# A change to a kernel

A Trainium2 kernel in raw Bass. Each change is traced through the code before it is run; then its result is given, and at the end why.

## The inputs

From the reference program:

~~~python
kernel_name = 'mk_rec_standalone_d1_rec_r8_88d6e7'
~~~

The reference program's inputs, by name, type and shape:

~~~text
r_visual: float32 [2048, 256]
r_user_id: int32 [2048]
r_hour: int32 [2048]
r_scale: float32 [2048, 1]
r_gender: int32 [2048]
r_age: int32 [2048]
r_attribute: int32 [2048]
L0_rec_user_emb: float32 [125000, 64]
L0_rec_hour_emb: float32 [24, 64]
L0_rec_gender_emb: float32 [2, 64]
L0_rec_age_emb: float32 [8, 64]
L0_rec_attr_emb: float32 [40, 64]
L0_rec_visu_w: float32 [64, 256]
L0_rec_visu_b: float32 [64]
L0_rec_fm_w: float32 [2, 125074]
L0_rec_fm_b: float32 [2]
L0_rec_w1: float32 [512, 384]
L0_rec_b1: float32 [512]
L0_rec_w2: float32 [512, 512]
L0_rec_b2: float32 [512]
L0_rec_w3: float32 [2, 512]
L0_rec_b3: float32 [2]
~~~

## The kernel

This version passes the check below. Parts that the changes do not touch are left out, as marked.

~~~python
import concourse.bass as bass
from concourse import mybir
from contextlib import ExitStack
P = 128
ROWS = 2048
GROUP = 256
TILES_PER_GROUP = GROUP // P
GROUPS = ROWS // GROUP
TILES = ROWS // P
EMB = 64
VIS = 256
HIDDEN = 512
HALF = HIDDEN // 2
KT = HIDDEN // P
FIELD_SIZES = (24, 2, 8, 40)
LOOKUP = sum(FIELD_SIZES)
BIAS_ROWS = 2
ROWS_A = LOOKUP + BIAS_ROWS
ROWS_B = LOOKUP - FIELD_SIZES[0]
USERS = 125000
VOCAB = USERS + LOOKUP
FM_COLS = 2 * EMB + 4
TAIL = TILES - 2 * TILES_PER_GROUP
ALONE = TILES - 2
FOLD_COLS = 2 * P
EARLY_COLS = FOLD_COLS + 3
VISW_COLS = 2 * EMB + 1
ADDED_TILES = 2
def rec_program(nc, visual, user_ids, lookup_inputs, scale_cols, user_emb, fm_user, hidden1_w, fold_w,
                early_in_dram, visu_w, identity, bias1, lookup_tables, w2, out_rows, out):
    fp32 = mybir.dt.float32
    fp32r = mybir.dt.float32r
    bf16 = mybir.dt.bfloat16
    i32 = mybir.dt.int32
    ALU = mybir.AluOpType
    ACT = mybir.ActivationFunctionType
    AX = mybir.AxisListType.X
    ctx = ExitStack()
    with ctx:
        def sb(name, shape, dt=fp32):
            return ctx.enter_context(nc.sbuf_tensor(name, shape, dt))
        def pb(name, shape, dt=fp32):
            return ctx.enter_context(nc.psum_tensor(name, shape, dt))
        def sem(name):
            return ctx.enter_context(nc.semaphore(name))
        def r(ap):
            return ap.bitcast(fp32r)
        ids = sb("ids", [P, TILES], i32)
        lookup_in = sb("lookup_in", [P, GROUPS, 2, GROUP], i32)
# ... lines 50 to 63 left out
        tab = sb("tab", [ROWS_A, FM_COLS])
        w2_raw = sb("w2_raw", [P, KT, HIDDEN])
        out_b = sb("out_b", [P, 3, HIDDEN])
        b2_b = out_b[:, 0, :]
        w3_b = out_b[:, 1:3, :]
        warm = sb("warm", [P, HIDDEN], bf16)
        visw_both = sb("visw_both", [P, 2, P])
        visw_lo = visw_both[:, :, 0:EMB]
        visw_hi = visw_both[:, :, EMB:P]
        w1_hi = sb("w1_hi", [P, HIDDEN])
        w1_lo = sb("w1_lo", [P, HIDDEN])
        w2_hi = sb("w2_hi", [P, KT, HIDDEN])
        w2_lo = sb("w2_lo", [P, KT, HIDDEN])
# ... lines 77 to 96 left out
        h_hi = sb("h_hi", [P, 2, KT, GROUP])
# ... lines 98 to 105 left out
        sum_sq = sb("sum_sq", [P, TILES])
        user_norm = sb("user_norm", [P, TILES])
        scale2 = sb("scale2", [P, TILES])
        norms = sb("norms", [P, 4, TILES])
        base_lin = sb("base_lin", [P, TILES, 2])
        base = sb("base", [P, TILES, 2])
        hidden2 = sb("hidden2", [P, ADDED_TILES, HIDDEN])
        dot_sink = sb("dot_sink", [P, 4, 2, HIDDEN])
        mlp = sb("mlp", [P, TILES, 2])
        half_dots = sb("half_dots", [P, 2])
        last_base = sb("last_base", [P, 2])
        logits = sb("logits", [P, ALONE, 2])
        top = sb("top", [P, ALONE])
# ... lines 119 to 128 left out
        ps_l2 = [pb(f"ps_l2_{j}", [P, HIDDEN]) for j in range(4)]
# ... lines 130 to 136 left out
        lookups_in = [sem(f"lookups_in{g}") for g in range(GROUPS)]
        visual_in = [sem(f"visual_in{g}") for g in range(GROUPS)]
        w1_in = sem("w1_in")
        w2_in = [sem(f"w2_in{k}") for k in range(KT)]
        out_rows_in = sem("out_rows_in")
        scale_c_in = sem("scale_c_in")
        user_in = [sem(f"user_in{g}") for g in range(GROUPS)]
        fm_rows_in = sem("fm_rows_in")
        out_done = sem("out_done")
        dve_step = sem("dve_step")
        act_step = sem("act_step")
        emb_idx_ready = sem("emb_idx_ready")
        fm_idx_ready = sem("fm_idx_ready")
        tables_tanh = sem("tables_tanh")
# ... lines 151 to 155 left out
        w2_hi_done = [sem(f"w2_hi_done{k}") for k in range(KT)]
        w2_lo_done = [sem(f"w2_lo_done{k}") for k in range(KT)]
        tab_hi_done = sem("tab_hi_done")
        tab_lo_done = sem("tab_lo_done")
        warm_zeroed = sem("warm_zeroed")
        bias_zeroed = sem("bias_zeroed")
        fold_marked = sem("fold_marked")
        fold_seeded = sem("fold_seeded")
        dots_done = sem("dots_done")
        scale_rounded = sem("scale_rounded")
        scale_merged = sem("scale_merged")
        hots_ready = sem("hots_ready")
        plain_ready = sem("plain_ready")
# ... lines 169 to 188 left out
        l2_seeded = sem("l2_seeded")
# ... lines 190 to 204 left out
        def tiles(g):
            return slice(g * TILES_PER_GROUP, (g + 1) * TILES_PER_GROUP)
        def codes(g):
            return lookup_in[:, g, 0, :]
        def scales(g):
            return lookup_in[:, g, 1, :].bitcast(fp32)
        def fold_bank(half):
            return (ps_fm, ps_l2[2])[half][:, 0:HALF]
        def xa_bank(g):
            return ps_xa
        def inputs_of(g):
            return xa_bank(g)[:, GROUP:2 * GROUP]
        def first_bank(m):
            return ps_h[m][:, 0, :] if m < 2 else ps_fm[:, (m - 2) * GROUP:(m - 1) * GROUP]
        def first_part(n):
            return (ps_h[n][:, 0, :], slice(n, n + 1)) if n < 2 else (ps_fm[:], slice(2, 4))
        def last_half(half):
            return ps_l2[(3, 0)[half]][:, half * HALF:(half + 1) * HALF]
        block = ctx.enter_context(nc.Block())
        @block.sync
        def _(sp):
            def group_in(g):
                sp.dma_start(vis_in[:, g], visual[:, g]).then_inc(visual_in[g], 16)
                sp.dma_start(lookup_in[:, g], lookup_inputs[:, g]).then_inc(lookups_in[g], 16)
            def w2_chunk(k):
                sp.dma_start(w2_raw[:, k, :], w2[:, k, :]).then_inc(w2_in[k], 16)
            sp.dma_start(ids[:], user_ids).then_inc(ids_in, 16)
            sp.dma_start(early[:], early_in_dram).then_inc(early_in, 16)
            sp.dma_start(fold_w_sb[:], fold_w).then_inc(fold_in, 16)
            sp.dma_start(visw_in[:], visu_w).then_inc(visw_in_done, 16)
            group_in(0)
            sp.dma_start(w1_raw[:], hidden1_w).then_inc(w1_in, 16)
            sp.dma_start(ident[:], identity).then_inc(ident_in, 16)
            sp.dma_start(vis_in[:, 1], visual[:, 1]).then_inc(visual_in[1], 16)
            w2_chunk(0)
            w2_chunk(1)
            w2_chunk(2)
            w2_chunk(3)
            sp.dma_start(lookup_in[:, 1], lookup_inputs[:, 1]).then_inc(lookups_in[1], 16)
            sp.dma_start(tab[:, 0:2 * EMB + 2], lookup_tables).then_inc(tab_in, 16)
            sp.dma_start(scale_c[:], scale_cols).then_inc(scale_c_in, 16)
            sp.dma_start(out_b[:], out_rows.rearrange("(a j) n -> a j n", a=1)
                         .to_broadcast([P, 3, HIDDEN])).then_inc(out_rows_in, 16)
            for g in range(2, GROUPS):
                group_in(g)
            sp.wait_ge(probs_done, 3)
            sp.dma_start(out, probs[:]).then_inc(out_done, 16)
            sp.wait_ge(out_done, 16)
        @block.gpsimd
        def _(pool):
            def gather_users(lo, hi):
                for t in range(lo, hi):
                    nc.gpsimd.indirect_dma_start(
                        out=user_rows[:, t, :], out_offset=None, in_=user_emb,
                        in_offset=bass.IndirectOffsetOnAxis(ap=emb_idx[:, t:t + 1], axis=0),
                    ).then_inc(user_in[t // TILES_PER_GROUP], 16)
            nc.gpsimd.memset(fold_bias[:], 0.0).then_inc(bias_zeroed, 1)
            pool.wait_ge(emb_idx_ready, 1)
            gather_users(0, 4)
            pool.wait_ge(w2_in[KT - 1], 16)
            gather_users(4, TILES)
            pool.wait_ge(fm_idx_ready, 1)
            for t in range(TILES):
                nc.gpsimd.indirect_dma_start(
                    out=fm_rows[:, t, :], out_offset=None, in_=fm_user,
                    in_offset=bass.IndirectOffsetOnAxis(ap=fm_idx[:, t:t + 1], axis=0),
                ).then_inc(fm_rows_in, 16)
            for g in range(GROUPS):
                pool.wait_ge(user_in[g], 16 * TILES_PER_GROUP)
            pool.wait_ge(fm_taken, GROUPS - 2)
            nc.gpsimd.tensor_tensor(out=fm_total[:, 0:TAIL, :], in0=fm_sum[:, 0:TAIL, :],
                                    in1=user_rows[:, 0:TAIL, :], op=ALU.add).then_inc(totals_ready, 1)
            pool.wait_ge(totals_ready, 1)
            nc.gpsimd.tensor_tensor(out=fm_sq[:, 0:TAIL, :], in0=fm_total[:, 0:TAIL, :],
                                    in1=fm_total[:, 0:TAIL, :], op=ALU.mult).then_inc(squares_ready, 1)
            for g in range(GROUPS - 2, GROUPS):
                pool.wait_ge(fm_taken, g + 1)
                nc.gpsimd.tensor_tensor(out=fm_total[:, tiles(g), :], in0=fm_sum[:, tiles(g), :],
                                        in1=user_rows[:, tiles(g), :], op=ALU.add).then_inc(totals_ready, 1)
            both = lambda x: x.rearrange("p (t a) -> p t a", a=1).to_broadcast([P, ALONE, 2])
            pool.wait_ge(dots_done, ALONE)
            pool.wait_ge(base_done, 1)
            nc.gpsimd.tensor_tensor(out=logits[:], in0=mlp[:, 0:ALONE, :], in1=base[:, 0:ALONE, :],
                                    op=ALU.add).then_inc(early_logits, 1)
            pool.wait_ge(early_top, 1)
            nc.gpsimd.tensor_tensor(out=shifted[:], in0=logits[:], in1=both(top[:]),
                                    op=ALU.subtract).then_inc(logits_shifted, 1)
            pool.wait_ge(exp_done, 1)
            nc.gpsimd.tensor_tensor(out=denom[:, 0:ALONE], in0=expd[:, 0:ALONE, 0], in1=expd[:, 0:ALONE, 1],
                                    op=ALU.add).then_inc(early_sums, 1)
            pool.wait_ge(early_inv, 1)
            nc.gpsimd.tensor_tensor(out=probs[:, 0:ALONE, :], in0=expd[:, 0:ALONE, :], in1=both(inv[:, 0:ALONE]),
                                    op=ALU.mult).then_inc(probs_done, 1)
        @block.scalar
        def _(act):
            def round_scale(g, parity):
                act.wait_ge(lookups_in[g], 16)
                if g >= 2:
                    act.wait_ge(scale_merged, g - 1)
                nc.scalar.activation(scale_signed[:, parity, :].bitcast(fp32r), scales(g), ACT.Copy,
                                     scale=sign_of).then_inc(scale_rounded, 1)
            def visual_hi(g, parity):
                act.wait_ge(visual_in[g], 16)
                nc.scalar.activation(r(vis_hi[:, parity, :, :]), vis_in[:, g], ACT.Copy).then_inc(vis_hi_done, 1)
            def projection_rest(g):
                act.wait_ge(vis_ready, g + 1)
                if g >= 1:
                    act.wait_ge(vis_summed, g)
                nc.scalar.activation(vis_rest[EMB:P, :], xa_bank(g)[0:EMB, 0:GROUP],
                                     ACT.Copy).then_inc(vis_rest_done, 1)
            def inputs_hi(g, parity):
                act.wait_ge(xa_ready, g + 1)
                act.wait_ge(vis_summed, g + 1)
                nc.scalar.activation(r(xa_hi[:, parity, :]), inputs_of(g), ACT.Identity,
                                     bias=visb).then_inc(xa_hi_done, 1)
            def fm_scale(g, parity):
                act.wait_ge(fm_ready, g + 1)
                ps = ps_fm[:, 0:TILES_PER_GROUP * FM_COLS].rearrange("p (t c) -> p t c", c=FM_COLS)
                nc.scalar.activation(fm_small[:, tiles(g), :], ps[:, :, 2 * EMB:FM_COLS], ACT.Copy)
                for t in range(TILES_PER_GROUP):
                    tile = g * TILES_PER_GROUP + t
                    last = nc.scalar.activation(face_scaled[:, parity, t, :], ps[:, t, EMB:2 * EMB], ACT.Copy,
                                                scale=scale_c[:, tile:tile + 1])
                last.then_inc(fm_face_done, 1)
            def user_norms(g):
                act.wait_ge(user_in[g], 16 * TILES_PER_GROUP)
                for t in range(g * TILES_PER_GROUP, (g + 1) * TILES_PER_GROUP):
                    last = nc.scalar.activation(norm_out[:, t, :], user_rows[:, t, :], ACT.Square,
                                                accum_out=user_norm[:, t:t + 1])
                last.then_inc(user_norm_done, 1)
            def total_norms(g):
                act.wait_ge(totals_ready, g - (GROUPS - 2) + 2)
                for t in range(g * TILES_PER_GROUP, (g + 1) * TILES_PER_GROUP):
                    last = nc.scalar.activation(total_out[:, t - TAIL, :], fm_total[:, t, :], ACT.Square,
                                                accum_out=sum_sq[:, t:t + 1])
                last.then_inc(sum_sq_done, 1)
            def hidden_hi(g, parity, j):
                act.wait_ge(h_ready, (g - 1) * 2 + j + 1)
                nc.scalar.activation(r(h_hi[:, parity, 2 * j:2 * j + 2, :]), ps_h[j][:],
                                     ACT.Relu).then_inc(h_hi_done, 1)
            def first_hi(n):
                bank, ks = first_part(n)
                act.wait_ge(first_ready, n + 1)
                nc.scalar.activation(r(h_hi[:, 0, ks, :]).rearrange("p k r -> p (k r)"), bank,
                                     ACT.Relu).then_inc(first_hi_done, 1)
            def seed(tile):
                if tile >= 4:
                    act.wait_ge(dots_done, tile - 3)
                elif tile == 2:
                    act.wait_ge(fold_lo_done, 2)
                nc.scalar.activation(ps_l2[tile % 4][:], b2_b, ACT.Copy).then_inc(l2_seeded, 1)
            def fold_half_hi(half):
                act.wait_ge(fold_done, half + 1)
                hc = slice(half * HALF, (half + 1) * HALF)
                nc.scalar.activation(r(fold_hi[:, hc]), fold_bank(half), ACT.Copy).then_inc(fold_hi_done, 1)
            def w2_split(k):
                act.wait_ge(w2_in[k], 16)
                nc.scalar.activation(r(w2_hi[:, k, :]), w2_raw[:, k, :], ACT.Copy).then_inc(w2_hi_done[k], 1)
            act.wait_ge(bias_zeroed, 1)
            nc.scalar.dma_start(fold_bias[LOOKUP:LOOKUP + 1, :], bias1).then_inc(bias_in, 16)
            act.wait_ge(early_in, 16)
            nc.scalar.activation(fold_t[EMB:P, 0, :], fold_t[EMB:P, 0, :], ACT.Tanh)
            nc.scalar.activation(fold_t[:, 1, :], fold_t[:, 1, :], ACT.Tanh).then_inc(tables_tanh, 1)
            act.wait_ge(visw_in_done, 16)
            nc.scalar.activation(r(visw_hi), visw, ACT.Copy).then_inc(visw_hi_done, 1)
            fold_half_hi(0)
            visual_hi(0, 0)
            round_scale(0, 0)
            fold_half_hi(1)
            projection_rest(0)
            act.wait_ge(w1_in, 16)
            nc.scalar.activation(r(w1_hi[:]), w1_raw[:], ACT.Copy).then_inc(w1_hi_done, 1)
            inputs_hi(0, 0)
            visual_hi(1, 1)
            first_hi(0)
            w2_split(0)
            first_hi(1)
            w2_split(1)
            first_hi(2)
            w2_split(2)
            w2_split(3)
            projection_rest(1)
            round_scale(1, 1)
            inputs_hi(1, 1)
            visual_hi(2, 0)
            act.wait_ge(tab_in, 16)
            nc.scalar.activation(tab[:, EMB:2 * EMB], tab[:, EMB:2 * EMB], ACT.Tanh).then_inc(act_step, 1)
            act.wait_ge(act_step, 1)
            nc.scalar.activation(norm_sink[:, 0, :], tab[:, 0:EMB], ACT.Square,
                                 accum_out=tab[:, 2 * EMB + 2:2 * EMB + 3])
            nc.scalar.activation(norm_sink[:, 1, :], tab[:, EMB:2 * EMB], ACT.Square,
                                 accum_out=tab[:, 2 * EMB + 3:2 * EMB + 4]).then_inc(act_step, 1)
            act.wait_ge(act_step, 2)
            nc.scalar.activation(r(tab_hi[:]), tab[:], ACT.Copy).then_inc(tab_hi_done, 1)
            act.wait_ge(out_rows_in, 16)
            seed(2)
            seed(3)
# ... lines 402 to 404 left out
            round_scale(2, 0)
            act.wait_ge(scale_c_in, 16)
            fm_scale(0, 0)
            seed(4)
# ... lines 409 to 439 left out
        def _(dve):
            linked = [0]
            def link(ins):
                linked[0] += 1
                ins.then_inc(dve_step, 1)
                dve.wait_ge(dve_step, linked[0])
            def merge_scale(g, parity):
                dve.wait_ge(scale_rounded, g + 1)
                nc.vector.scalar_tensor_tensor(out=scale_part[:, parity, :], in0=scales(g), scalar=rest_of,
                                               in1=scale_signed[:, parity, :], op0=ALU.mult,
                                               op1=ALU.add).then_inc(scale_merged, 1)
            def plain_hot(g, parity):
                nc.vector.tensor_scalar(r(hot[:, parity, :]), codes(g)[0:ROWS_A, :], code_of[0:ROWS_A, :], None,
                                        ALU.is_equal).then_inc(plain_ready, 1)
            def scaled_hot(g, parity):
                dve.wait_ge(scale_merged, g + 1)
                nc.vector.scalar_tensor_tensor(out=r(hot_scaled[:, parity, :]), in0=codes(g), scalar=code_of,
                                               in1=scale_part[:, parity, :], op0=ALU.is_equal,
                                               op1=ALU.mult).then_inc(hots_ready, 1)
            def make_hots(g, parity):
                merge_scale(g, parity)
                plain_hot(g, parity)
                scaled_hot(g, parity)
            def visual_lo(g, parity):
                dve.wait_ge(vis_hi_done, g + 1)
                nc.vector.tensor_tensor(r(vis_lo[:, parity, :, :]), vis_in[:, g], vis_hi[:, parity, :, :],
                                        ALU.subtract).then_inc(vis_lo_done, 1)
            def sum_projection(g):
                dve.wait_ge(vis_rest_done, g + 1)
                nc.vector.tensor_tensor(out=inputs_of(g)[EMB:P, :], in0=xa_bank(g)[EMB:P, 0:GROUP],
                                        in1=vis_rest[EMB:P, :], op=ALU.add).then_inc(vis_summed, 1)
            def inputs_lo(g, parity):
                dve.wait_ge(xa_hi_done, g + 1)
                nc.vector.scalar_tensor_tensor(out=r(xa_lo[:, parity, :]), in0=inputs_of(g), scalar=visb,
                                               in1=xa_hi[:, parity, :], op0=ALU.add,
                                               op1=ALU.subtract).then_inc(xa_lo_done, 1)
            def hidden_lo(g, parity, j):
                dve.wait_ge(h_hi_done, (g - 1) * 2 + j + 1)
                nc.vector.scalar_tensor_tensor(out=r(h_lo[:, parity, 2 * j:2 * j + 2, :]), in0=ps_h[j][:],
                                               scalar=0.0, in1=h_hi[:, parity, 2 * j:2 * j + 2, :],
                                               op0=ALU.max, op1=ALU.subtract).then_inc(h_lo_done, 1)
            def first_lo(n):
                bank, ks = first_part(n)
                dve.wait_ge(first_hi_done, n + 1)
                nc.vector.scalar_tensor_tensor(out=r(h_lo[:, 0, ks, :]).rearrange("p k r -> p (k r)"), in0=bank,
                                               scalar=0.0, in1=h_hi[:, 0, ks, :].rearrange("p k r -> p (k r)"),
                                               op0=ALU.max, op1=ALU.subtract).then_inc(first_lo_done, 1)
            def fm_take(g, parity):
                dve.wait_ge(fm_face_done, g + 1)
                ps = ps_fm[:, 0:TILES_PER_GROUP * FM_COLS].rearrange("p (t c) -> p t c", c=FM_COLS)
                nc.vector.tensor_tensor(out=fm_sum[:, tiles(g), :], in0=ps[:, :, 0:EMB],
                                        in1=face_scaled[:, parity, :, :], op=ALU.add).then_inc(fm_taken, 1)
            def output_dots(tile):
                dve.wait_ge(l2_ready, tile + 1)
                rows = ps_l2[tile % 4][:]
                if tile < ADDED_TILES:
                    link(nc.vector.tensor_tensor(out=hidden2[:, tile, :], in0=rows, in1=b2_b, op=ALU.add))
                    rows = hidden2[:, tile, :]
                for j in range(2):
                    last = nc.vector.scalar_tensor_tensor(
                        out=dot_sink[:, tile % 4, j, :], in0=rows, scalar=0.0, in1=w3_b[:, j, :],
                        op0=ALU.max, op1=ALU.mult, accum_out=mlp[:, tile, j:j + 1])
                last.then_inc(dots_done, 1)
            def fold_half_lo(half):
                dve.wait_ge(fold_hi_done, half + 1)
                hc = slice(half * HALF, (half + 1) * HALF)
                nc.vector.tensor_tensor(r(fold_lo[:, hc]), fold_bank(half), fold_hi[:, hc],
                                        ALU.subtract).then_inc(fold_lo_done, 1)
            def w2_rest(k):
                dve.wait_ge(w2_hi_done[k], 1)
                nc.vector.tensor_tensor(r(w2_lo[:, k, :]), w2_raw[:, k, :], w2_hi[:, k, :],
                                        ALU.subtract).then_inc(w2_lo_done[k], 1)
            nc.vector.memset(warm[:], 0.0).then_inc(warm_zeroed, 1)
            dve.wait_ge(ids_in, 16)
            for n, (size, idx, ready) in enumerate(((USERS, emb_idx, emb_idx_ready), (VOCAB, fm_idx, fm_idx_ready))):
                link(nc.vector.tensor_scalar(id_neg[:, n, :], ids[:], 0.0, float(size), ALU.is_lt, ALU.mult))
                link(nc.vector.tensor_tensor(id_wrap[:, n, :], id_neg[:, n, :], ids[:], ALU.add))
                nc.vector.tensor_scalar(idx[:], id_wrap[:, n, :], 0.0, float(size - 1), ALU.max,
                                        ALU.min).then_inc(ready, 1)
            dve.wait_ge(fold_marked, 1)
            dve.wait_ge(bias_in, 16)
            for half in range(2):
                nc.vector.tensor_copy(out=fold_bank(half),
                                      in_=fold_bias[:, half * HALF:(half + 1) * HALF]).then_inc(fold_seeded, 1)
            dve.wait_ge(visw_hi_done, 1)
            nc.vector.tensor_tensor(r(visw_lo), visw, visw_hi,
                                    ALU.subtract).then_inc(visw_lo_done, 1)
            fold_half_lo(0)
            visual_lo(0, 0)
            merge_scale(0, 0)
            scaled_hot(0, 0)
            fold_half_lo(1)
            sum_projection(0)
            dve.wait_ge(w1_hi_done, 1)
            nc.vector.tensor_tensor(r(w1_lo[:]), w1_raw[:], w1_hi[:], ALU.subtract).then_inc(w1_lo_done, 1)
            inputs_lo(0, 0)
            visual_lo(1, 1)
            first_lo(0)
            first_lo(1)
            w2_rest(0)
            first_lo(2)
            w2_rest(1)
            w2_rest(2)
            w2_rest(3)
            sum_projection(1)
            plain_hot(0, 0)
            make_hots(1, 1)
            inputs_lo(1, 1)
            visual_lo(2, 0)
            dve.wait_ge(tab_hi_done, 1)
            nc.vector.tensor_tensor(r(tab_lo[:]), tab[:], tab_hi[:], ALU.subtract).then_inc(tab_lo_done, 1)
            dve.wait_ge(out_rows_in, 16)
            output_dots(0)
# ... lines 553 to 597 left out
            def alone_shift(n, added):
                link(nc.vector.scalar_tensor_tensor(out=negated[:, n, :], in0=mlp[:, ALONE + n, :], scalar=-1.0,
                                                    in1=added, op0=ALU.mult, op1=ALU.subtract))
                nc.vector.tensor_tensor(lowest[:, n:n + 1], negated[:, n, 0:1], negated[:, n, 1:2],
                                        ALU.min).then_inc(alone_low, 1)
            def alone_probs(n):
                dve.wait_ge(alone_exp, n + 1)
                link(nc.vector.reciprocal(inv[:, ALONE + n:ALONE + n + 1], denom[:, ALONE + n:ALONE + n + 1]))
                nc.vector.tensor_scalar(probs[:, ALONE + n, :], expd[:, ALONE + n, :],
                                        inv[:, ALONE + n:ALONE + n + 1], None,
                                        ALU.mult).then_inc(probs_done, 1)
# ... lines 609 to 613 left out
            for half in range(2):
                hc = slice(half * HALF, (half + 1) * HALF)
                if half:
# ... lines 617 to 619 left out
                    link(nc.vector.tensor_tensor(last_base[:], base[:, TILES - 1, :], half_dots[:], ALU.add))
                dve.wait_ge(l2_ready, TILES - 1 + half + 1)
                for j in range(2):
                    last = nc.vector.scalar_tensor_tensor(
# ... lines 624 to 632 left out
        def _(pe):
            def project(g, parity):
                passes = [(x, k) for x in (vis_hi, vis_lo) for k in range(2)]
                for n, (x, k) in enumerate(passes):
                    if n == 0:
                        pe.wait_ge(vis_hi_done, g + 1)
                    elif n == 2:
                        pe.wait_ge(vis_lo_done, g + 1)
                    last = nc.tensor.matmul(xa_bank(g)[:, 0:GROUP], r(visw_both[:, k, :]), r(x[:, parity, k, :]),
                                            start=(n == 0), stop=(n == len(passes) - 1))
                last.then_inc(vis_ready, 1)
            def transpose_users(g):
                pe.wait_ge(user_in[g], 16 * TILES_PER_GROUP)
                pe.wait_ge(vis_rest_done, g + 1)
                for t in range(TILES_PER_GROUP):
                    last = nc.tensor.matmul(inputs_of(g)[0:EMB, t * P:(t + 1) * P],
                                            user_rows[:, g * TILES_PER_GROUP + t, :], ident[:],
                                            start=True, stop=True, is_transpose=True)
                last.then_inc(xa_ready, 1)
            def layer1_tables(m, parity, start=True):
                o = ps_h[m // 2][:, m % 2, :]
                mc = slice(m * P, (m + 1) * P)
                nc.tensor.matmul(o, r(fold_hi[:, mc]), r(hot_scaled[:, parity, :]), start=start, stop=False)
                nc.tensor.matmul(o, r(fold_lo[0:ROWS_A, mc]), r(hot_scaled[0:ROWS_A, parity, :]),
                                 start=False, stop=False)
            def layer1_hi(m, parity):
                o = ps_h[m // 2][:, m % 2, :]
                mc = slice(m * P, (m + 1) * P)
                nc.tensor.matmul(o, r(w1_hi[:, mc]), r(xa_hi[:, parity, :]), start=False, stop=False)
                nc.tensor.matmul(o, r(w1_lo[:, mc]), r(xa_hi[:, parity, :]), start=False, stop=False)
            def layer1_lo(m, parity, stop=True):
                last = nc.tensor.matmul(ps_h[m // 2][:, m % 2, :], r(w1_hi[:, m * P:(m + 1) * P]),
                                        r(xa_lo[:, parity, :]), start=False, stop=stop)
                if m % 2 == 1:
                    last.then_inc(h_ready, 1)
            def layer1(g, parity):
                pe.wait_ge(hots_ready, g + 1)
                pe.wait_ge(xa_lo_done, g + 1)
                for m in range(KT):
                    layer1_tables(m, parity)
                    layer1_hi(m, parity)
                    layer1_lo(m, parity)
            def lookups(g, parity):
                pe.wait_ge(plain_ready, g + 1)
                if g >= 1:
                    pe.wait_ge(fm_taken, g)
                for t in range(TILES_PER_GROUP):
                    o = ps_fm[:, t * FM_COLS:(t + 1) * FM_COLS]
                    h = r(hot[:, parity, t * P:(t + 1) * P])
                    nc.tensor.matmul(o, h, r(tab_hi[:]), start=True, stop=False)
                    last = nc.tensor.matmul(o, h, r(tab_lo[:]), start=False, stop=True)
                last.then_inc(fm_ready, 1)
            def layer2(g, parity, t, users=None):
                tile = 2 * g + t
                if tile >= ADDED_TILES:
                    pe.wait_ge(l2_seeded, tile - ADDED_TILES + 1)
                o = ps_l2[tile % 4][:]
                tc = slice(t * P, (t + 1) * P)
                for k in range(KT):
                    if t == 0 and k % 2 == 0:
                        pe.wait_ge(h_lo_done, (g - 1) * 2 + k // 2 + 1)
                    hi = r(h_hi[:, parity, k, tc])
                    nc.tensor.matmul(o, hi, r(w2_hi[:, k, :]), start=(k == 0 and tile < ADDED_TILES), stop=False,
                                     skip_group_check=True)
                    nc.tensor.matmul(o, hi, r(w2_lo[:, k, :]), start=False, stop=False, skip_group_check=True)
                    last = nc.tensor.matmul(o, r(h_lo[:, parity, k, tc]), r(w2_hi[:, k, :]), start=False,
                                            stop=(k == KT - 1), skip_group_check=True)
                    if k == 0 and users is not None:
                        transpose_users(users)
                last.then_inc(l2_ready, 1)
            def first_layer2():
                for k in range(KT):
                    pe.wait_ge(first_lo_done, min(k, 2) + 1)
                    pe.wait_ge(w2_hi_done[k], 1)
                    for t in range(TILES_PER_GROUP):
                        tc = slice(t * P, (t + 1) * P)
                        nc.tensor.matmul(ps_l2[t][:], r(h_hi[:, 0, k, tc]), r(w2_hi[:, k, :]), start=(k == 0),
                                         stop=False)
                        nc.tensor.matmul(ps_l2[t][:], r(h_lo[:, 0, k, tc]), r(w2_hi[:, k, :]), start=False,
                                         stop=False)
                for k in range(KT):
                    pe.wait_ge(w2_lo_done[k], 1)
                    for t in range(TILES_PER_GROUP):
                        last = nc.tensor.matmul(ps_l2[t][:], r(h_hi[:, 0, k, t * P:(t + 1) * P]), r(w2_lo[:, k, :]),
                                                start=False, stop=(k == KT - 1))
                        if k == KT - 1:
                            last.then_inc(l2_ready, 1)
                    if k == 0:
                        transpose_users(1)
            def last_layer2(half):
                pe.wait_ge(l2_seeded, TILES - ADDED_TILES + half)
                hc = slice(half * HALF, (half + 1) * HALF)
                tc = slice(P, 2 * P)
                o = last_half(half)
                for k in range(KT):
                    hi = r(h_hi[:, 1, k, tc])
                    nc.tensor.matmul(o, hi, r(w2_hi[:, k, hc]), start=False, stop=False, skip_group_check=True)
                    nc.tensor.matmul(o, hi, r(w2_lo[:, k, hc]), start=False, stop=False, skip_group_check=True)
                    last = nc.tensor.matmul(o, r(h_lo[:, 1, k, tc]), r(w2_hi[:, k, hc]), start=False,
                                            stop=(k == KT - 1), skip_group_check=True)
                last.then_inc(l2_ready, 1)
            def keep_warm(count, bank):
                for _ in range(count):
                    last = nc.tensor.matmul(bank, warm[:, 0:P], warm[:], start=True, stop=True)
                return last
            pe.wait_ge(warm_zeroed, 1)
            keep_warm(1, ps_fm[:])
            keep_warm(1, ps_l2[2][:]).then_inc(fold_marked, 1)
            keep_warm(8, ps_l2[3][:])
            pe.wait_ge(fold_seeded, 2)
            pe.wait_ge(tables_tanh, 1)
            pe.wait_ge(fold_in, 16)
            for half in range(2):
                hc = slice(half * HALF, (half + 1) * HALF)
                for n in range(2):
                    last = nc.tensor.matmul(fold_bank(half), fold_t[:, n, :], fold_w_sb[:, n, hc], start=False,
                                            stop=(n == 1), skip_group_check=True)
                last.then_inc(fold_done, 1)
            keep_warm(3, ps_l2[0][:])
            pe.wait_ge(visw_lo_done, 1)
            project(0, 0)
            keep_warm(2, ps_l2[0][:])
            pe.wait_ge(hots_ready, 1)
            for m in range(KT):
                pe.wait_ge(fold_lo_done, m // 2 + 1)
                nc.tensor.matmul(first_bank(m), r(fold_hi[:, m * P:(m + 1) * P]), r(hot_scaled[:, 0, :]),
                                 start=(m < 3), stop=False)
                nc.tensor.matmul(first_bank(m), r(fold_lo[0:ROWS_A, m * P:(m + 1) * P]),
                                 r(hot_scaled[0:ROWS_A, 0, :]), start=False, stop=False)
            pe.wait_ge(ident_in, 16)
            transpose_users(0)
            keep_warm(2, ps_l2[0][:])
            pe.wait_ge(w1_lo_done, 1)
            pe.wait_ge(xa_hi_done, 1)
            for m in range(2):
                nc.tensor.matmul(first_bank(m), r(w1_hi[:, m * P:(m + 1) * P]), r(xa_hi[:, 0, :]), start=False,
                                 stop=False)
                nc.tensor.matmul(first_bank(m), r(w1_lo[:, m * P:(m + 1) * P]), r(xa_hi[:, 0, :]), start=False,
                                 stop=False)
            pe.wait_ge(xa_lo_done, 1)
            for m in range(KT):
                if m >= 2:
# ... lines 775 to 785 left out
            project(2, 0)
            pe.wait_ge(tab_lo_done, 1)
            lookups(0, 0)
            for g in range(1, GROUPS - 2):
# ... lines 790 to 804 left out
def kernel(r_visual, r_user_id, r_hour, r_scale, r_gender, r_age, r_attribute, L0_rec_user_emb,
# ... lines 806 to 823 left out
    lookup_inputs = np.stack([code_rows.reshape(P, GROUPS, GROUP),
                              scale_rows.view(np.int32).reshape(P, GROUPS, GROUP)], axis=2)
# ... lines 826 to 838 left out
    lookup_tables = np.zeros((ROWS_A, 2 * EMB + 2), f32)
# ... lines 840 to 850 left out
    visu_w = np.asarray(L0_rec_visu_w).T.reshape(2, P, EMB).transpose(1, 0, 2).reshape(P, -1)
    visu_b = np.concatenate([np.zeros(EMB, f32), np.asarray(L0_rec_visu_b)])[:, None]
    arrays = {
# ... lines 854 to 859 left out
        "hidden1_w": np.concatenate([user_w, vis_w]),
        "fold_w": fold_w,
        "early_in_dram": np.concatenate([fold_tables.reshape(P, -1), consts], axis=1),
        "visu_w": np.concatenate([visu_w, visu_b], axis=1),
        "identity": np.eye(P, dtype=f32),
        "bias1": np.asarray(L0_rec_b1)[None, :],
        "lookup_tables": lookup_tables,
        "w2": np.asarray(L0_rec_w2).T.reshape(KT, P, HIDDEN).transpose(1, 0, 2),
        "out_rows": np.concatenate([np.asarray(L0_rec_b2)[None, :], L0_rec_w3]),
    }
    arrays = {name: np.ascontiguousarray(a) for name, a in arrays.items()}
    nc = bacc.Bacc("TRN2", target_bir_lowering=False, num_devices=1)
    aps = [nc.dram_tensor(name, a.shape, mybir.dt.from_np(a.dtype), kind="ExternalInput").ap()
           for name, a in arrays.items()]
    out = nc.dram_tensor("out", (P, TILES, 2), mybir.dt.float32, kind="ExternalOutput").ap()
# ... lines 875 to 878 left out
~~~

## The check

Each version is built for the chip and then run in the instruction-level simulator with its race detector on. The run must end, and the outputs must be finite and agree with the reference within bounds. A version can fail by a data race, a semaphore race, a deadlock, NaN or inf, wrong values, a read of memory that it has not written, or a refusal by the build. The simulator fills memory that was never written with NaN and refuses most reads of bytes that still belong to an earlier tile.

## Change 1, to the kernel above

~~~diff
--- before.py
+++ after.py
@@ -25,9 +25,9 @@
 FOLD_COLS = 2 * P
 EARLY_COLS = FOLD_COLS + 3
 VISW_COLS = 2 * EMB + 1
-ADDED_TILES = 2
+FIRST_TILES = 2
 def rec_program(nc, visual, user_ids, lookup_inputs, scale_cols, user_emb, fm_user, hidden1_w, fold_w,
-                early_in_dram, visu_w, identity, bias1, lookup_tables, w2, out_rows, out):
+                early_in_dram, visu_w, identity, bias1, bias2, lookup_tables, w2, out_rows, out):
     fp32 = mybir.dt.float32
     fp32r = mybir.dt.float32r
     bf16 = mybir.dt.bfloat16
@@ -67,6 +67,8 @@
         b2_b = out_b[:, 0, :]
         w3_b = out_b[:, 1:3, :]
         warm = sb("warm", [P, HIDDEN], bf16)
+        seed_bias = sb("seed_bias", [P, HIDDEN])
+        seed_ones = sb("seed_ones", [P, P])
         visw_both = sb("visw_both", [P, 2, P])
         visw_lo = visw_both[:, :, 0:EMB]
         visw_hi = visw_both[:, :, EMB:P]
@@ -109,7 +111,6 @@
         norms = sb("norms", [P, 4, TILES])
         base_lin = sb("base_lin", [P, TILES, 2])
         base = sb("base", [P, TILES, 2])
-        hidden2 = sb("hidden2", [P, ADDED_TILES, HIDDEN])
         dot_sink = sb("dot_sink", [P, 4, 2, HIDDEN])
         mlp = sb("mlp", [P, TILES, 2])
         half_dots = sb("half_dots", [P, 2])
@@ -159,6 +160,8 @@
         tab_lo_done = sem("tab_lo_done")
         warm_zeroed = sem("warm_zeroed")
         bias_zeroed = sem("bias_zeroed")
+        seed_bias_in = sem("seed_bias_in")
+        ones_ready = sem("ones_ready")
         fold_marked = sem("fold_marked")
         fold_seeded = sem("fold_seeded")
         dots_done = sem("dots_done")
@@ -236,11 +239,12 @@
             sp.dma_start(w1_raw[:], hidden1_w).then_inc(w1_in, 16)
             sp.dma_start(ident[:], identity).then_inc(ident_in, 16)
             sp.dma_start(vis_in[:, 1], visual[:, 1]).then_inc(visual_in[1], 16)
+            sp.dma_start(lookup_in[:, 1], lookup_inputs[:, 1]).then_inc(lookups_in[1], 16)
+            sp.wait_ge(user_in[0], 16)
             w2_chunk(0)
             w2_chunk(1)
             w2_chunk(2)
             w2_chunk(3)
-            sp.dma_start(lookup_in[:, 1], lookup_inputs[:, 1]).then_inc(lookups_in[1], 16)
             sp.dma_start(tab[:, 0:2 * EMB + 2], lookup_tables).then_inc(tab_in, 16)
             sp.dma_start(scale_c[:], scale_cols).then_inc(scale_c_in, 16)
             sp.dma_start(out_b[:], out_rows.rearrange("(a j) n -> a j n", a=1)
@@ -259,6 +263,7 @@
                         in_offset=bass.IndirectOffsetOnAxis(ap=emb_idx[:, t:t + 1], axis=0),
                     ).then_inc(user_in[t // TILES_PER_GROUP], 16)
             nc.gpsimd.memset(fold_bias[:], 0.0).then_inc(bias_zeroed, 1)
+            nc.gpsimd.memset(seed_bias[:], 0.0).then_inc(bias_zeroed, 1)
             pool.wait_ge(emb_idx_ready, 1)
             gather_users(0, 4)
             pool.wait_ge(w2_in[KT - 1], 16)
@@ -362,20 +367,23 @@
                 nc.scalar.activation(r(w2_hi[:, k, :]), w2_raw[:, k, :], ACT.Copy).then_inc(w2_hi_done[k], 1)
             act.wait_ge(bias_zeroed, 1)
             nc.scalar.dma_start(fold_bias[LOOKUP:LOOKUP + 1, :], bias1).then_inc(bias_in, 16)
+            act.wait_ge(bias_zeroed, 2)
+            nc.scalar.dma_start(seed_bias[0:1, :], bias2).then_inc(seed_bias_in, 16)
             act.wait_ge(early_in, 16)
             nc.scalar.activation(fold_t[EMB:P, 0, :], fold_t[EMB:P, 0, :], ACT.Tanh)
             nc.scalar.activation(fold_t[:, 1, :], fold_t[:, 1, :], ACT.Tanh).then_inc(tables_tanh, 1)
             act.wait_ge(visw_in_done, 16)
             nc.scalar.activation(r(visw_hi), visw, ACT.Copy).then_inc(visw_hi_done, 1)
-            fold_half_hi(0)
             visual_hi(0, 0)
             round_scale(0, 0)
+            fold_half_hi(0)
             fold_half_hi(1)
             projection_rest(0)
             act.wait_ge(w1_in, 16)
             nc.scalar.activation(r(w1_hi[:]), w1_raw[:], ACT.Copy).then_inc(w1_hi_done, 1)
             inputs_hi(0, 0)
             visual_hi(1, 1)
+            round_scale(1, 1)
             first_hi(0)
             w2_split(0)
             first_hi(1)
@@ -384,7 +392,6 @@
             w2_split(2)
             w2_split(3)
             projection_rest(1)
-            round_scale(1, 1)
             inputs_hi(1, 1)
             visual_hi(2, 0)
             act.wait_ge(tab_in, 16)
@@ -492,9 +499,6 @@
             def output_dots(tile):
                 dve.wait_ge(l2_ready, tile + 1)
                 rows = ps_l2[tile % 4][:]
-                if tile < ADDED_TILES:
-                    link(nc.vector.tensor_tensor(out=hidden2[:, tile, :], in0=rows, in1=b2_b, op=ALU.add))
-                    rows = hidden2[:, tile, :]
                 for j in range(2):
                     last = nc.vector.scalar_tensor_tensor(
                         out=dot_sink[:, tile % 4, j, :], in0=rows, scalar=0.0, in1=w3_b[:, j, :],
@@ -510,6 +514,8 @@
                 nc.vector.tensor_tensor(r(w2_lo[:, k, :]), w2_raw[:, k, :], w2_hi[:, k, :],
                                         ALU.subtract).then_inc(w2_lo_done[k], 1)
             nc.vector.memset(warm[:], 0.0).then_inc(warm_zeroed, 1)
+            link(nc.vector.memset(seed_ones[:], 0.0))
+            nc.vector.memset(seed_ones[0:1, :], 1.0).then_inc(ones_ready, 1)
             dve.wait_ge(ids_in, 16)
             for n, (size, idx, ready) in enumerate(((USERS, emb_idx, emb_idx_ready), (VOCAB, fm_idx, fm_idx_ready))):
                 link(nc.vector.tensor_scalar(id_neg[:, n, :], ids[:], 0.0, float(size), ALU.is_lt, ALU.mult))
@@ -524,10 +530,10 @@
             dve.wait_ge(visw_hi_done, 1)
             nc.vector.tensor_tensor(r(visw_lo), visw, visw_hi,
                                     ALU.subtract).then_inc(visw_lo_done, 1)
-            fold_half_lo(0)
             visual_lo(0, 0)
             merge_scale(0, 0)
             scaled_hot(0, 0)
+            fold_half_lo(0)
             fold_half_lo(1)
             sum_projection(0)
             dve.wait_ge(w1_hi_done, 1)
@@ -542,8 +548,8 @@
             w2_rest(2)
             w2_rest(3)
             sum_projection(1)
+            make_hots(1, 1)
             plain_hot(0, 0)
-            make_hots(1, 1)
             inputs_lo(1, 1)
             visual_lo(2, 0)
             dve.wait_ge(tab_hi_done, 1)
@@ -684,16 +690,15 @@
                 last.then_inc(fm_ready, 1)
             def layer2(g, parity, t, users=None):
                 tile = 2 * g + t
-                if tile >= ADDED_TILES:
-                    pe.wait_ge(l2_seeded, tile - ADDED_TILES + 1)
+                if tile >= FIRST_TILES:
+                    pe.wait_ge(l2_seeded, tile - FIRST_TILES + 1)
                 o = ps_l2[tile % 4][:]
                 tc = slice(t * P, (t + 1) * P)
                 for k in range(KT):
                     if t == 0 and k % 2 == 0:
                         pe.wait_ge(h_lo_done, (g - 1) * 2 + k // 2 + 1)
                     hi = r(h_hi[:, parity, k, tc])
-                    nc.tensor.matmul(o, hi, r(w2_hi[:, k, :]), start=(k == 0 and tile < ADDED_TILES), stop=False,
-                                     skip_group_check=True)
+                    nc.tensor.matmul(o, hi, r(w2_hi[:, k, :]), start=False, stop=False, skip_group_check=True)
                     nc.tensor.matmul(o, hi, r(w2_lo[:, k, :]), start=False, stop=False, skip_group_check=True)
                     last = nc.tensor.matmul(o, r(h_lo[:, parity, k, tc]), r(w2_hi[:, k, :]), start=False,
                                             stop=(k == KT - 1), skip_group_check=True)
@@ -706,21 +711,21 @@
                     pe.wait_ge(w2_hi_done[k], 1)
                     for t in range(TILES_PER_GROUP):
                         tc = slice(t * P, (t + 1) * P)
-                        nc.tensor.matmul(ps_l2[t][:], r(h_hi[:, 0, k, tc]), r(w2_hi[:, k, :]), start=(k == 0),
-                                         stop=False)
+                        nc.tensor.matmul(ps_l2[t][:], r(h_hi[:, 0, k, tc]), r(w2_hi[:, k, :]), start=False,
+                                         stop=False, skip_group_check=True)
                         nc.tensor.matmul(ps_l2[t][:], r(h_lo[:, 0, k, tc]), r(w2_hi[:, k, :]), start=False,
-                                         stop=False)
+                                         stop=False, skip_group_check=True)
                 for k in range(KT):
                     pe.wait_ge(w2_lo_done[k], 1)
                     for t in range(TILES_PER_GROUP):
                         last = nc.tensor.matmul(ps_l2[t][:], r(h_hi[:, 0, k, t * P:(t + 1) * P]), r(w2_lo[:, k, :]),
-                                                start=False, stop=(k == KT - 1))
+                                                start=False, stop=(k == KT - 1), skip_group_check=True)
                         if k == KT - 1:
                             last.then_inc(l2_ready, 1)
                     if k == 0:
                         transpose_users(1)
             def last_layer2(half):
-                pe.wait_ge(l2_seeded, TILES - ADDED_TILES + half)
+                pe.wait_ge(l2_seeded, TILES - FIRST_TILES + half)
                 hc = slice(half * HALF, (half + 1) * HALF)
                 tc = slice(P, 2 * P)
                 o = last_half(half)
@@ -738,7 +743,12 @@
             pe.wait_ge(warm_zeroed, 1)
             keep_warm(1, ps_fm[:])
             keep_warm(1, ps_l2[2][:]).then_inc(fold_marked, 1)
-            keep_warm(8, ps_l2[3][:])
+            keep_warm(3, ps_l2[3][:])
+            pe.wait_ge(ones_ready, 1)
+            pe.wait_ge(seed_bias_in, 16)
+            for t in range(FIRST_TILES):
+                nc.tensor.matmul(ps_l2[t][:], seed_ones[:], seed_bias[:], start=True, stop=True)
+            keep_warm(1, ps_l2[3][:])
             pe.wait_ge(fold_seeded, 2)
             pe.wait_ge(tables_tanh, 1)
             pe.wait_ge(fold_in, 16)
@@ -748,10 +758,10 @@
                     last = nc.tensor.matmul(fold_bank(half), fold_t[:, n, :], fold_w_sb[:, n, hc], start=False,
                                             stop=(n == 1), skip_group_check=True)
                 last.then_inc(fold_done, 1)
-            keep_warm(3, ps_l2[0][:])
+            keep_warm(3, ps_l2[3][:])
             pe.wait_ge(visw_lo_done, 1)
             project(0, 0)
-            keep_warm(2, ps_l2[0][:])
+            keep_warm(2, ps_l2[3][:])
             pe.wait_ge(hots_ready, 1)
             for m in range(KT):
                 pe.wait_ge(fold_lo_done, m // 2 + 1)
@@ -761,7 +771,7 @@
                                  r(hot_scaled[0:ROWS_A, 0, :]), start=False, stop=False)
             pe.wait_ge(ident_in, 16)
             transpose_users(0)
-            keep_warm(2, ps_l2[0][:])
+            keep_warm(2, ps_l2[3][:])
             pe.wait_ge(w1_lo_done, 1)
             pe.wait_ge(xa_hi_done, 1)
             for m in range(2):
@@ -863,6 +873,7 @@
         "visu_w": np.concatenate([visu_w, visu_b], axis=1),
         "identity": np.eye(P, dtype=f32),
         "bias1": np.asarray(L0_rec_b1)[None, :],
+        "bias2": np.asarray(L0_rec_b2)[None, :],
         "lookup_tables": lookup_tables,
         "w2": np.asarray(L0_rec_w2).T.reshape(KT, P, HIDDEN).transpose(1, 0, 2),
         "out_rows": np.concatenate([np.asarray(L0_rec_b2)[None, :], L0_rec_w3]),
~~~

### Trace

1. Hunks in order.
- `ADDED_TILES` becomes `FIRST_TILES`; `rec_program` gains `bias2`.
- New SBUF `seed_bias` [128,512] and `seed_ones` [128,128]; `hidden2` is removed; new semaphores `seed_bias_in` and `ones_ready`.
- Sync: the `lookup_in[:, 1]` load moves ahead of the w2 chunks, and `sp.wait_ge(user_in[0], 16)` is added before them.
- Pool: a second memset increments `bias_zeroed`.
- Scalar: a DMA fills `seed_bias[0:1]`; `fold_half_hi(0)` moves after `round_scale(0, 0)`; `round_scale(1, 1)` moves before `first_hi(0)`.
- Vector: the `hidden2` add and its link go; two memsets of `seed_ones` come; `fold_half_lo(0)` moves after `scaled_hot(0, 0)`; `make_hots(1, 1)` moves before `plain_hot(0, 0)`.
- Tensor: `layer2` and `first_layer2` use `start=False`; two seed matmuls write `ps_l2[0]` and `ps_l2[1]`; warm-up matmuls move from `ps_l2[0]` to `ps_l2[3]`.
- Host: the `bias2` array is added.

2. Names and space. `bias2` stands between `bias1` and `lookup_tables` in both the parameter list and the `arrays` dict. The call itself is left out. SBUF per partition changes by 2048 + 512 − 4096 = −1536 bytes. No printed line still uses `hidden2` or `ADDED_TILES`.

3. Are all bytes of `seed_bias` and `seed_ones` written before PE reads them? Pool zeroes all of `seed_bias` (`bias_zeroed` reaches 2), Scalar passes `act.wait_ge(bias_zeroed, 2)` and then loads row 0, and PE passes `pe.wait_ge(seed_bias_in, 16)`, a single DMA's full count. On Vector, `link` makes the zero memset complete before `seed_ones[0:1, :]` gets 1.0, and that one raises `ones_ready`. The product is row 0 of ones against b2, so every one of 128 output rows holds b2. Both operands are fp32 in SBUF and the output is 512 fp32, one bank.

4. Do the seeds survive until `first_layer2`? The seed matmul has `start=True`, which sets the bits of all 512 columns. The Trainium skill's PSUM page says a matmul without the first flag adds where the bit is set and overwrites where it is clear. The old `keep_warm(..., ps_l2[0][:])` calls, with `start=True`, would have destroyed the bank-0 seed; all three now name `ps_l2[3]`. Printed writers between the seed and `first_layer2` touch `ps_fm`, `ps_l2[2]`, `ps_xa`, `ps_h` and `ps_l2[3]`. For k=0..3 the twelve products per tile add to b2, so `output_dots(0)` and `output_dots(1)` no longer need the add. The value is the same as before. Lines 775 to 785 are partly left out, but the change does not touch them.

5. Does `ps_l2[3]` collide with `seed(3)` on Scalar, which has no wait of its own? The last `keep_warm(2, ps_l2[3][:])` precedes the layer-1 matmuls on PE. Scalar's `first_hi(0)` waits on `first_ready`, and matmuls complete in program order. `seed(3)` comes later on Scalar. That closes it. `seed(4)` into bank 0 waits `dots_done` 1, after the reads of tile 0.

6. Can the reordering of the fold halves make a cycle? PE passes `fold_marked` before its new waits; the DMA for `seed_bias_in` needs only Pool. Fold matmuls need `fold_seeded` 2 and `tables_tanh`. Scalar then runs `visual_hi(0)`, `round_scale(0)` and `fold_half_hi(0)`, which waits `fold_done` 1. Vector runs `visual_lo(0)`, `merge_scale(0)` and `scaled_hot(0)` before `fold_half_lo(0)`. PE needs `vis_hi_done`, `vis_lo_done`, `hots_ready` 1 and then `fold_lo_done` 1. Each producer lies earlier than its wait; no cycle arises.

7. `round_scale(1, 1)` writes `scale_signed` parity 1 and raises `scale_rounded` to 2; `merge_scale(1)` waits 2. It needs `lookups_in[1]`, now issued before Sync's new wait.

8. Now `plain_ready`. The first increment comes from group 1, the second from `plain_hot(0, 0)`. Can `lookups(0, 0)`, waiting for 1, read `hot[:, 0]` too early? PE first passes `pe.wait_ge(tab_lo_done, 1)`, raised by a Vector subtract that follows `plain_hot(0, 0)` in that engine's queue. The PSUM page calls the Vector queue strict FIFO, and the increment fires on completion, so the write is finished. `lookups(1)` waits 2, which needs both. The misnumbering is harmless here. `hots_ready` still counts 0 then 1.

9. `bias_zeroed` 1 of 2: both increments are Pool memsets in program order, with the first one raising 1. The second writes a different buffer. The Scalar wait for 1 is met by the first memset.

10. The new Sync wait: `sp.wait_ge(user_in[0], 16)`. Who increments? `gather_users(0, 4)` runs `.then_inc(user_in[t // TILES_PER_GROUP], 16)`, so tiles 0 and 1 both add 16 to `user_in[0]`, final value 32. Pool issues tile 1 right after tile 0, with no wait between them. Which DMA meets 16?

11. The DMA page says each engine posts +1 as its share lands, that nothing orders DMAs across the 16 engines, and that with two DMAs in flight on one semaphore an intermediate threshold can be passed by a mixture of both. At 16, the count may be all of tile 0, or, say, 10 from tile 0 and 6 from tile 1. Every other printed wait on `user_in` asks for `16 * TILES_PER_GROUP` = 32, the unambiguous total.

12. Does the ambiguity spoil data? After it Sync only issues `w2_chunk(0)`, which reads no user row, so values are safe and no deadlock follows: the gathers stand before Pool's `w2_in` wait. But the wait can be met by different unordered increments, which is itself the fault the check names, whether or not data depends on it.

13. Weighing. Data flow, bits, banks and cycles close. The one open fault is `sp.wait_ge(user_in[0], 16)` against two concurrent +16 gathers. It exists on every schedule, since nothing separates the two issues. The residual doubt is whether the detector accepts two gathers from one Pool queue as ordered. The forecast is a semaphore race; if it were accepted, the riskiest access would be `lookups(0, 0)`, closed by the `tab_lo_done` wait.

Verdict before the run: it fails with a semaphore race (chance of passing: 31 in 100).

### Result

The version failed with a semaphore race.

~~~text
SemaphoreRace: SP (I-63) waits for semaphore $130 user_in0 >= 16, which can be met by Pool (I-92) (incremented it to 16) and also by Pool (I-95) (incremented it to 32): on hardware the wait may pass after either.
~~~

## Trying a fix

Steps 10 to 13 found this fault. The message names it: SP's `sp.wait_ge(user_in[0], 16)` (I-63) can be met by either Pool gather, I-92 or I-95, whose total is 32. The wait has to ask for both, as every other printed `user_in` wait does.

~~~diff
--- before.py
+++ after.py
@@ -241,5 +241,5 @@
             sp.dma_start(vis_in[:, 1], visual[:, 1]).then_inc(visual_in[1], 16)
             sp.dma_start(lookup_in[:, 1], lookup_inputs[:, 1]).then_inc(lookups_in[1], 16)
-            sp.wait_ge(user_in[0], 16)
+            sp.wait_ge(user_in[0], 16 * TILES_PER_GROUP)
             w2_chunk(0)
             w2_chunk(1)
~~~

The count 32 needs both gathers of group 0, and nothing else printed increments `user_in[0]`, so no partial mixture meets the wait. Sync still holds back the w2 chunks, and Pool issues both gathers before its own `w2_in` wait, so no cycle arises. The remaining risk is a second fault hidden by the first, such as a left-out PE line that still warms `ps_l2[0]` over its seed, or the reordered `plain_ready` counts. Both look less likely than a pass. Chance of passing: 87 in 100.

The patched version passed the check.

The run confirms that 32 passes the check; the patched version was not run on a chip. The patch cures the fault, since a threshold of 32 needs both gathers. It also orders more than a wait on one gather would: Sync now holds every load behind the wait until tile 1's rows have landed too. No run tested the other hunks alone.

## Why change 1 failed

The rule behind the message: a wait for at least a count is a semaphore race when an increment that it does not count can also meet it in place of one that it counts, and is ordered neither after the wait nor after the increments that it counts. At 16 either gather can meet the wait, and the other is such an increment. Before the change Sync had no wait on `user_in[0]`, and the waits on the other engines asked for the total, which only both gathers reach; that protected these lines. By the code, Sync's loads after the wait read no user row, and its final store of `probs` has its own wait on `probs_done`, so only the moment of those loads would shift on a chip (not run).

The trace in hindsight. The forecast before the run was right, and by the real cause: steps 10 and 11 found it. Step 12 rightly separated the check's objection from data damage, but it is too narrow in saying that Sync only issues `w2_chunk(0)` after the wait: the other w2 chunks, further loads and the output store follow, though none of them reads a user row. The recounted numbers hold: −1536 bytes of SBUF and 12 products per tile. Step 4 calls lines 775 to 785 partly left out, but they are left out whole, and its "same as before" holds only up to the order of the additions, since b2 now goes in first. The result settles step 13's doubt: for this wait the checker does not order the increments of these two gathers from one Pool queue. The patched version keeps the reordered `plain_ready` increments, the seed matmuls and the moved fold halves, and passes with them together, which fits steps 3 to 9 as far as the simulator goes. Steps 2 and 4 touched left-out lines and said so. Step 5 did not: no printed line increments `first_ready`, so its place after the last warm-up matmuls rests on left-out lines. Step 5 is also too wide in saying that those warm-up matmuls precede the layer-1 matmuls, since the `fold_hi` and `fold_lo` matmuls into `first_bank(m)` stand before them.

To carry over. When a change adds a wait below the total on a semaphore that several DMAs in flight increment, check whether more than one of them can meet it; wait for the total, give the one DMA a semaphore of its own, or order the other increments after the wait or after the increments that it counts.
